# A change to a kernel

A Trainium2 kernel in raw Bass. Each change is traced through the code before it is run; then its result is given, and at the end why.

## The inputs

From the reference program:

~~~python
kernel_name = 'mk_xattn_seq_d2_seqx_r2_9c2c71'
~~~

The reference program's inputs, by name, type and shape:

~~~text
x: float32 [2, 1024, 512]
ctx_1024: float32 [2, 2048, 512]
mask_1x1xSxS_ik0: int32 [1, 1, 1024, 1024]
L0_xattn_Wq: float32 [512, 512]
L0_xattn_bq: float32 [512]
L0_xattn_Wk: float32 [512, 512]
L0_xattn_bk: float32 [512]
L0_xattn_Wv: float32 [512, 512]
L0_xattn_bv: float32 [512]
L0_xattn_Wo: float32 [512, 512]
L0_xattn_bo: float32 [512]
L0_xattn_W1: float32 [512, 2048]
L0_xattn_b1: float32 [2048]
L0_xattn_W2: float32 [2048, 512]
L0_xattn_b2: float32 [512]
L1_xattn_sa_qw: float32 [512, 512]
L1_xattn_sa_qb: float32 [512]
L1_xattn_sa_kw: float32 [512, 512]
L1_xattn_sa_kb: float32 [512]
L1_xattn_sa_vw: float32 [512, 512]
L1_xattn_sa_vb: float32 [512]
L1_xattn_sa_ow: float32 [512, 512]
L1_xattn_sa_ob: float32 [512]
L1_xattn_ca_qw: float32 [512, 512]
L1_xattn_ca_qb: float32 [512]
L1_xattn_ca_kw: float32 [512, 512]
L1_xattn_ca_kb: float32 [512]
L1_xattn_ca_vw: float32 [512, 512]
L1_xattn_ca_vb: float32 [512]
L1_xattn_ca_ow: float32 [512, 512]
L1_xattn_ca_ob: float32 [512]
L1_xattn_w1: float32 [512, 2048]
L1_xattn_b1: float32 [2048]
L1_xattn_w2: float32 [2048, 512]
L1_xattn_b2: float32 [512]
L1_xattn_g1: float32 [512]
L1_xattn_be1: float32 [512]
L1_xattn_g2: float32 [512]
L1_xattn_be2: float32 [512]
L1_xattn_g3: float32 [512]
L1_xattn_be3: float32 [512]
~~~

## The kernel

This version passes the check below. Parts that the changes do not touch are left out, as marked.

~~~python
from contextlib import ExitStack
import concourse.bass as bass
from concourse import mybir
F32 = mybir.dt.float32
F32R = mybir.dt.float32r
BF16 = mybir.dt.bfloat16
I32 = mybir.dt.int32
ALU = mybir.AluOpType
ACT = mybir.ActivationFunctionType
AX = mybir.AxisListType
P = 128
D = 512
KT = D // P
HEADS = 16
HD = D // HEADS
B = 2
SQ = 1024
CH = 512
RT = CH // P
UNITS = B * HEADS
# ... lines 21 to 24 left out
def ds(start, size):
    return bass.ds(start, size)
class Core:
# ... lines 28 to 34 left out
    def sbuf(self, name, shape, dtype=F32):
        return self.stack.enter_context(self.nc.sbuf_tensor(f"{self.tag}_{name}", shape, dtype))
    def psum(self, name, shape, dtype=F32):
        return self.stack.enter_context(self.nc.psum_tensor(f"{self.tag}_{name}", shape, dtype))
    def sem(self, name):
        self.sems.append(self.nc.alloc_semaphore(f"{self.tag}_{name}"))
        return self.sems[-1]
def row_bias(vector, parts=P):
# ... lines 43 to 58 left out
def project(nc, const, tag, src, chunks_per_batch, mats):
    CB = chunks_per_batch
# ... lines 61 to 64 left out
    with ExitStack() as stack:
        core = Core(nc, stack, tag)
# ... lines 67 to 94 left out
        def _(sp):
# ... lines 96 to 106 left out
            def load(c):
                sp.dma_start(x[:, c % 2], src[c * CH:(c + 1) * CH, :].rearrange("(r p) d -> p r d", p=P)).then_inc(
                    x_loaded[c % 2], 16)
# ... lines 110 to 133 left out
        def _(pe):
            with pe.Fori(0, B) as b:
                for j in range(CB):
                    c = b * CB + j
                    pe.wait_ge(x_loaded[j % 2], b * (CB // 2 * 16) + 16 * (j // 2 + 1))
                    for k in range(KT):
                        pe.wait_ge(x_done, c * KT + k + 1)
                        for r in range(RT):
                            turn = nc.tensor.transpose(ps_x[:, k % 2, r * P:(r + 1) * P],
# ... lines 143 to 145 left out
                    for m, mat in enumerate(mats):
                        pe.wait_ge(w_done, m + 1)
                        for g in range(4):
# ... lines 149 to 151 left out
                            for k in range(KT):
# ... lines 153 to 159 left out
                                for i, (stationary, moving) in enumerate(pairs):
                                    mm = nc.tensor.matmul(out, stationary, moving, start=(k == 0 and i == 0),
# ... lines 162 to 164 left out
        def _(act):
            for m in range(M):
                act.wait_ge(w_loaded[m], 32)
                nc.scalar.activation(w_hi[:, m], w_stage[:, m], ACT.Copy).then_inc(w_split, 1)
            with act.Fori(0, B) as b:
                for j in range(CB):
                    c = b * CB + j
                    for k in range(KT):
                        act.wait_ge(x_turned, c * KT + k + 1)
                        nc.scalar.activation(xT_hi[:, k, :], ps_x[:, k % 2, :], ACT.Copy).then_inc(x_hi_done, 1)
                    for i, m in enumerate(T_MATS):
                        for g in range(4):
                            act.wait_ge(y_ready, c * GROUPS + m * 4 + g + 1)
                            act.wait_ge(t_stored[g], c * (len(T_MATS) * 32) + (i + 1) * 32 - 16)
                            nc.scalar.activation(t_hi[:, g, :], ps_y[:, g, :], ACT.Identity,
                                                 bias=b_col[:, m, g:g + 1]).then_inc(t_hi_done, 1)
        @block.vector
        def _(dve):
            dve.sem_inc(x_done, 2)
            dve.sem_inc(y_done, 4)
# ... lines 185 to 187 left out
            with dve.Fori(0, B) as b:
                for j in range(CB):
                    c = b * CB + j
                    for k in range(KT):
                        dve.wait_ge(x_hi_done, c * KT + k + 1)
                        nc.vector.tensor_tensor(xT_lo[:, k, :], ps_x[:, k % 2, :], xT_hi[:, k, :].bitcast(F32),
                                                ALU.subtract).then_inc(x_done, 1)
                    for m, mat in enumerate(mats):
                        for g in range(4):
                            if mat[0] == "T":
                                dve.wait_ge(t_hi_done, c * TG + T_MATS.index(m) * 4 + g + 1)
                                nc.vector.scalar_tensor_tensor(out=t_lo[:, g, :], in0=ps_y[:, g, :], scalar=b_col[:, m, g:g + 1],
                                                               in1=t_hi[:, g, :].bitcast(F32), op0=ALU.add,
                                                               op1=ALU.subtract).then_inc(y_done, 1)
                            else:
                                v = V_MATS.index(m)
                                dve.wait_ge(y_ready, c * GROUPS + m * 4 + g + 1)
                                if g == 0:
                                    dve.wait_ge(v_stored[v], 16 * (c + 1))
# ... lines 207 to 246 stand in the diff
        q_live = core.sem("q_live")
        s_ready = core.sem("s_ready")
        s_done = core.sem("s_done")
        top_chain = core.sem("top_chain")
        parts_done = core.sem("parts_done")
        row_ready = core.sem("row_ready")
# ... lines 253 to 344 stand in the diff
                    if mask:
# ... lines 346 to 429 stand in the diff
                dve.wait_ge(top_chain, at + 2)
                nc.vector.tensor_tensor(rest[:, 0], top[:], parts[:, :, 0], ALU.subtract).then_inc(top_chain, 1)
                dve.wait_ge(top_chain, at + 3)
                nc.vector.tensor_copy(parts[:, :, 1], rest[:, 0]).then_inc(top_chain, 1)
                dve.wait_ge(top_chain, at + 4)
# ... lines 435 to 477 stand in the diff
        self.rows_ready, self.per_chunk, self.credit = rows_ready, per_chunk, credit
        self.g_row = core.sbuf("g_row", [P, D])
        self.s_row = core.sbuf("s_row", [P, D])
        self.stats = core.sbuf("stats", [P, RT, 6])
        self.mv = core.sbuf("mv", [P, RT, 2])
        self.eps = core.sbuf("eps", [P, 1])
        self.pace = core.sbuf("pace", [P, 8])
        self.std = core.sbuf("std", [P, RT])
        self.rstd = core.sbuf("rstd", [P, RT])
        self.loaded = core.sem("norm_loaded")
# ... lines 488 to 494 left out
        self.done = core.sem("norm_done")
    def sync_start(self, sp):
        sp.dma_start(self.g_row[:], row_bias(self.gain)).then_inc(self.loaded, 16)
        sp.dma_start(self.s_row[:], row_bias(self.shift)).then_inc(self.loaded, 16)
# ... lines 499 to 502 left out
    def vector(self, dve, y, c):
# ... lines 504 to 508 left out
        nc.vector.memset(self.pace[:], 0.0)
# ... lines 510 to 512 left out
        nc.vector.reciprocal(self.rstd[:], self.std[:]).then_inc(self.rstd_done, 1)
        dve.wait_ge(self.rstd_done, c + 1)
        for r in range(RT):
            nc.vector.tensor_scalar(y[:, r, :], y[:, r, :], self.mv[:, r, 0:1], self.rstd[:, r:r + 1], ALU.subtract,
                                    ALU.mult).then_inc(self.centred, 1)
    def scalar(self, act, c):
        act.wait_ge(self.var_done, c * RT + RT)
        self.nc.scalar.activation(self.std[:], self.mv[:, :, 1], ACT.Sqrt, bias=self.eps[:, 0:1]).then_inc(self.std_done, 1)
    def pool(self, pool, y, c):
        pool.wait_ge(self.loaded, 32)
        for r in range(RT):
            pool.wait_ge(self.centred, c * RT + r + 1)
# ... lines 525 to 531 stand in the diff
        w_stage = core.sbuf("w_stage", [P, KT, D])
        w_hi = core.sbuf("w_hi", [P, KT, D], F32R)
# ... lines 534 to 539 stand in the diff
        ps_y = core.psum("ps_y", [P, 8, CH])
        w_loaded = core.sem("w_loaded")
        b_loaded = core.sem("b_loaded")
        w_hi_done = core.sem("w_hi_done")
# ... lines 544 to 549 stand in the diff
        y_ready = core.sem("y_ready")
        y_done = core.sem("y_done")
        stored = [core.sem(f"stored{s}") for s in range(2)]
        row_norm = RowNorm(nc, core, *norm, y_done, RT, 8) if norm else None
# ... lines 554 to 567 stand in the diff
                        y_loaded[j], 16)
        @block.tensor
        def _(pe):
            with pe.Fori(0, B) as b:
                for j in range(CB):
                    c = b * CB + j
                    pe.wait_ge(w_done, 1)
                    pe.wait_ge(o_done, c + 1)
                    for r in range(RT):
                        pe.wait_ge(y_done, c * RT + r + 1)
                        rows = slice(r * P, (r + 1) * P)
                        for k in range(KT):
                            for i, (stationary, moving) in enumerate(((o_hi[:, j, k, rows], w_hi[:, k, :]),
                                                                      (o_hi[:, j, k, rows], w_lo[:, k, :]),
                                                                      (o_lo[:, j, k, rows], w_hi[:, k, :]))):
                                mm = nc.tensor.matmul(ps_y[:, j * RT + r, :], stationary, moving, start=(k == 0 and i == 0),
                                                      stop=(k == KT - 1 and i == 2))
                        mm.then_inc(y_ready, 1)
        @block.scalar
        def _(act):
            act.wait_ge(w_loaded, 16)
            nc.scalar.activation(w_hi[:], w_stage[:], ACT.Copy).then_inc(w_hi_done, 1)
            if norm:
# ... lines 591 to 597 stand in the diff
                        row_norm.scalar(act, b * CB + j)
        @block.vector
        def _(dve):
# ... lines 601 to 609 stand in the diff
                for j in range(CB):
                    c = b * CB + j
                    dve.wait_ge(biased, c + 1)
                    for r in range(RT):
                        dve.wait_ge(y_ready, c * RT + r + 1)
                        nc.vector.tensor_tensor(y[:, j, r, :], ps_y[:, j * RT + r, :], y[:, j, r, :], ALU.add).then_inc(y_done, 1)
                    if norm:
                        row_norm.vector(dve, y[:, j], c)
        @block.gpsimd
        def _(pool):
            pool.wait_ge(b_loaded, 16)
            with pool.Fori(0, B) as b:
                for j in range(CB):
                    pool.wait_ge(y_loaded[j], (b + 1) * 16)
                    nc.gpsimd.tensor_tensor(y[:, j], y[:, j], b_row[:].unsqueeze(1).broadcast_to([P, RT, D]), ALU.add).then_inc(
                        biased, 1)
                for j in range(CB):
                    c = b * CB + j
                    if norm:
                        row_norm.pool(pool, y[:, j], c)
                        pool.wait_ge(row_norm.done, (c + 1) * RT)
                    else:
                        pool.wait_ge(y_done, (c + 1) * RT + 8)
                    pool.dma_start(out[ds(pool.snap(c * CH), CH), :].rearrange("(r p) d -> p r d", p=P), y[:, j]).then_inc(stored[j], 16)
            for j in range(CB):
                pool.wait_ge(stored[j], B * 16)
def feed_forward(nc, const, tag, src, w1, b1, w2, b2, function, norm, out):
    CB = SQ // CH
    F = w1.shape[1]
    FT = F // P
    WP = 4
    HR = 3
    with ExitStack() as stack:
        core = Core(nc, stack, tag)
        w_stage = core.sbuf("w_stage", [P, 2, F])
        w1_hi = core.sbuf("w1_hi", [P, KT, F], F32R)
        w1_lo = core.sbuf("w1_lo", [P, KT, F], F32R)
        w2_hi = core.sbuf("w2_hi", [P, FT, D], F32R)
        w2_lo = core.sbuf("w2_lo", [P, FT, D], F32R)
        b1_col = core.sbuf("b1_col", [P, FT])
        b2_row = core.sbuf("b2_row", [P, D])
        y = core.sbuf("y", [P, 2, RT, D])
# ... lines 652 to 674 left out
        stored = [core.sem(f"stored{s}") for s in range(2)]
# ... lines 676 to 689 left out
        def _(sp):
# ... lines 691 to 695 left out
            def load_rows(b, j):
                row = (b * CB + j) * CH
# ... lines 698 to 701 left out
            for n in range(NP):
                if n >= 2:
                    sp.wait_ge(w_done, n - 1)
                at, _, _ = piece(n)
                to = w_stage[:, n % 2, :] if n < WP else w_stage[:, n % 2, :].rearrange("p (k d) -> p k d", d=D)
# ... lines 707 to 712 left out
        def _(pe):
            with pe.Fori(0, B) as b:
                for j in range(CB):
                    c = b * CB + j
                    pe.wait_ge(x_loaded[j], (b + 1) * 16)
                    for k in range(KT):
                        pe.wait_ge(x_done, c * KT + k + 1)
                        for r in range(RT):
                            turn = nc.tensor.transpose(ps_x[:, k % 2, r * P:(r + 1) * P], y[:, j, r, k * P:(k + 1) * P],
# ... lines 722 to 724 left out
                    def hidden(t):
# ... lines 726 to 728 left out
                        for k in range(KT):
                            for i, (stationary, moving) in enumerate(((w1_hi[:, k, cols], xT_hi[:, k, :]),
                                                                      (w1_lo[:, k, cols], xT_hi[:, k, :]),
                                                                      (w1_hi[:, k, cols], xT_lo[:, k, :]))):
                                mm = nc.tensor.matmul(ps_h[:, t % 2, :], stationary, moving, start=(k == 0 and i == 0),
# ... lines 734 to 809 left out
        def _(pool):
# ... lines 811 to 826 left out
def prepare_mask(nc, const, tag, mask, neg_out, negT_out, live_out):
    T = SQ // P
    with ExitStack() as stack:
        core = Core(nc, stack, tag)
        m_in = core.sbuf("m_in", [P, T, SQ], I32)
        off = core.sbuf("off", [P, T, SQ], BF16)
        neg = core.sbuf("neg", [P, T, SQ], BF16)
        negT = core.sbuf("negT", [P, T, SQ], BF16)
        all_off = core.sbuf("all_off", [P, T])
        live = core.sbuf("live", [P, T], BF16)
# ... lines 837 to 840 left out
        loaded = core.sem("loaded")
# ... lines 842 to 849 left out
        stored = core.sem("stored")
        block = stack.enter_context(nc.Block())
        @block.sync
        def _(sp):
# ... lines 854 to 862 left out
        def _(dve):
# ... lines 864 to 871 left out
            nc.vector.tensor_scalar(weight[:], all_off[:], 1.0, -NEG, ALU.add, ALU.mult).then_inc(live_done, 1)
            dve.wait_ge(live_done, 2)
            for t in range(T):
                nc.vector.tensor_scalar(neg[:, t, :], off[:, t, :], weight[:, t:t + 1], None, ALU.mult).then_inc(neg_done, 1)
        @block.tensor
        def _(pe):
            pe.wait_ge(live_done, 1)
            for t in range(T):
                mm = nc.tensor.matmul(ps_l[:, t, :], live[:, t:t + 1].broadcast_to([P, P]), const["identb"][:],
                                      start=True, stop=True)
            mm.then_inc(rows_ready, 1)
            pe.wait_ge(neg_done, T)
            for k in range(T):
                pe.wait_ge(negT_done, k + 1)
                for t in range(T):
                    turn = nc.tensor.transpose(ps_n[:, k % 4, t * P:(t + 1) * P], neg[:, t, k * P:(k + 1) * P],
                                               const["identb"][:])
                turn.then_inc(neg_turned, 1)
        @block.scalar
        def _(act):
            act.sem_inc(negT_done, 4)
            act.wait_ge(rows_ready, 1)
            nc.scalar.activation(live_row[:], ps_l[:], ACT.Copy).then_inc(rows_done, 1)
            for k in range(T):
                act.wait_ge(neg_turned, k + 1)
                nc.scalar.activation(negT[:, k, :], ps_n[:, k % 4, :], ACT.Copy).then_inc(negT_done, 1)
_INS = ["x", "ctx_1024", "mask_1x1xSxS_ik0"] + [f"L0_xattn_{n}" for n in
        ("Wq", "bq", "Wk", "bk", "Wv", "bv", "Wo", "bo", "W1", "b1", "W2", "b2")] + [f"L1_xattn_{n}" for n in
        ("sa_qw", "sa_qb", "sa_kw", "sa_kb", "sa_vw", "sa_vb", "sa_ow", "sa_ob", "ca_qw", "ca_qb", "ca_kw", "ca_kb",
         "ca_vw", "ca_vb", "ca_ow", "ca_ob", "w1", "b1", "w2", "b2", "g1", "be1", "g2", "be2", "g3", "be3")]
def build_program(nc, ins, out):
    x = ins["x"].rearrange("b s d -> (b s) d")
    context = ins["ctx_1024"].rearrange("b s d -> (b s) d")
    mask = ins["mask_1x1xSxS_ik0"].rearrange("a b q k -> (a b q) k")
# ... lines 906 to 908 left out
    SC = ins["ctx_1024"].shape[1]
    def dram(name, shape, dtype=F32):
        return nc.dram_tensor(name, shape, dtype).ap()
    def keys(name, s):
        return dram(f"{name}_hi", (B * D, s)), dram(f"{name}_lo", (B * D, s))
    k0, k2, k1 = keys("k0", SC), keys("k2", SC), keys("k1", SQ)
# ... lines 915 to 921 stand in the diff
    live = dram("live", (P, SQ))
    with ExitStack() as stack:
        const = {
            "ident": stack.enter_context(nc.sbuf_tensor("ident", [P, P], F32)),
            "identb": stack.enter_context(nc.sbuf_tensor("identb", [P, P], BF16)),
            "ones": stack.enter_context(nc.sbuf_tensor("ones", [P, HD], F32)),
        }
        make_identities(nc, const)
# ... lines 930 to 946 stand in the diff
    import concourse.bacc as _bacc
    from concourse import mybir as _mybir
    from concourse.bass_utils import run_bass_kernel_spmd as _run
    nc = _bacc.Bacc("TRN2", target_bir_lowering=False, num_devices=1)
    arrays, aps = {}, {}
    for name in _INS:
        a = _np.ascontiguousarray(inputs[name])
        arrays[f"in_{name}"] = a
        aps[name] = nc.dram_tensor(f"in_{name}", a.shape, _mybir.dt.from_np(a.dtype), kind="ExternalInput").ap()
    shape = tuple(inputs["x"].shape)
    out = nc.dram_tensor("out_rows", shape, F32, kind="ExternalOutput").ap()
# ... lines 958 to 960 left out
~~~

## The check

Each version is built for the chip and then run in the instruction-level simulator with its race detector on. The run must end, and the outputs must be finite and agree with the reference within bounds. A version can fail by a data race, a semaphore race, a deadlock, NaN or inf, wrong values, a read of memory that it has not written, or a refusal by the build. The simulator fills memory that was never written with NaN and refuses most reads of bytes that still belong to an earlier tile. The race detector takes semaphore waits and drains, with what follows from them, as order. Queue order serves between TensorE's matmuls and transposes, except in the row-tile case below; on another engine it does not order a compute instruction's write after an earlier compute instruction's read, whatever the distance. It also counts as data races, when nothing orders them, two engines on one PSUM bank and 32-partition quadrant, reads included; two matmuls from different row tiles of one tiling mode into one bank and quadrant; and two Pool instructions in which different Q7 cores both read or both write the same 16 partitions, the cores being counted from each operand's start partition. A wait on an engine's compute instruction covers its earlier compute instructions. Most reads of SBUF or PSUM bytes last written under another tensor's name are refused, padding included.

## Change 1, to the kernel above

~~~diff
--- before.py
+++ after.py
@@ -207,40 +207,57 @@
                                 nc.vector.tensor_tensor(v_out[:, v, :, g, :], ps_y[:, g, :].rearrange("p (h d) -> p h d", h=HEADS),
                                                         b_row[:, m, :].rearrange("p (h d) -> p h d", h=HEADS),
                                                         ALU.add).then_inc(y_done, 1)
-def attention(nc, const, tag, k_hi, k_lo, q_hi, q_lo, values, outT, mask=None):
+def attention(nc, const, tag, k_hi, k_lo, q_hi, q_lo, values, outT, sums, mask=None):
     S = k_hi.shape[1]
     KB = S // P
     QB = SQ // P
     HALVES = S // 1024
     NS = QB * HALVES
     SLOTS = 4
-    PR = 4
+    PR = 8
+    PAIRS = KB // 2
+    PAIR_SLOTS = 4
+    BLOCKS = KB // 4
     ROWS = 3 * HD + 3
-    AHEAD = ([1, 1, 2] * 4 + [0] * 4) if KB == 16 else [2, 1, 2, 1, 2, 0, 0, 0]
-    TURN = (13, 14) if KB == 16 else (6, 7)
-    assert sum(AHEAD) == NS and len(AHEAD) == KB
+    LEAD = 4
+    AHEAD = [1, 1, 0, 2] * BLOCKS
+    TURN = NS - LEAD + 1
+    assert sum(AHEAD) == NS and NS == KB
     LOADS = 7 * 16
+    LAST = UNITS - 1
+    LOOPS = UNITS // SLOTS - 1
+    uses, step_uses = [], []
+    for k in range(KB):
+        now = [("tile", n) for n in range(sum(AHEAD[:k]), sum(AHEAD[:k + 1]))] + ([("turn", 0)] if k == TURN else [])
+        step_uses.append([(len(uses) + x, use) for x, use in enumerate(now)])
+        uses += now
+    assert len(uses) == NS + 1 and all(kind == "tile" for kind, _ in uses[-2:])
+    PROLOGUE = NS + 1 + LEAD
     with ExitStack() as stack:
         core = Core(nc, stack, tag)
         k_st = core.sbuf("k_st", [P, SLOTS, S], F32R)
         q_st = core.sbuf("q_st", [P, SLOTS, SQ], F32R)
         v_sb = core.sbuf("v_sb", [P, SLOTS, KB, HD])
         prob = core.sbuf("prob", [P, PR, SQ])
-        mx = core.sbuf("mx", [P, NS])
+        pair = core.sbuf("pair", [P, PAIR_SLOTS, SQ])
+        mx = core.sbuf("mx", [P, 2, NS])
         top = core.sbuf("top", [P, QB])
         rest = core.sbuf("rest", [P, 2, QB])
         parts = core.sbuf("parts", [P, QB, 3], BF16)
-        recip = core.sbuf("recip", [P, 2, CH])
+        o_odd = core.sbuf("o_odd", [P, CH])
+        d_odd = core.sbuf("d_odd", [P, CH])
         o_sb = core.sbuf("o_sb", [P, 2, CH])
+        d_sb = core.sbuf("d_sb", [P, 2, CH])
         if mask:
             neg = core.sbuf("neg", [P, QB, S], BF16)
             negT = core.sbuf("negT", [P, KB, SQ], BF16)
             live = core.sbuf("live", [P, SQ])
             junk = core.sbuf("junk", [P, NS, S], BF16)
-            pace = core.sbuf("pace", [P, 8])
+            pace = core.sbuf("pace", [P, NS])
         ps_s = core.psum("ps_s", [P, 2, 2, CH])
         ps_t = core.psum("ps_t", [P, 2, CH])
-        ps_o = core.psum("ps_o", [P, 2, CH])
+        ps_o = core.psum("ps_o", [P, CH])
+        ps_d = core.psum("ps_d", [P, CH])
         loaded = [core.sem(f"loaded{s}") for s in range(SLOTS)]
         mask_loaded = core.sem("mask_loaded")
         minus_ones = core.sem("minus_ones")
@@ -253,92 +270,124 @@
         row_done = core.sem("row_done")
         t_ready = core.sem("t_ready")
         exp_done = core.sem("exp_done")
-        pv_done = core.sem("pv_done")
-        recip_done = core.sem("recip_done")
-        o_done = core.sem("o_done")
+        pair_done = core.sem("pair_done")
+        v_done = core.sem("v_done")
+        d_done = core.sem("d_done")
+        o_half = core.sem("o_half")
+        d_half = core.sem("d_half")
+        o_out = core.sem("o_out")
+        d_out = core.sem("d_out")
         stored = [core.sem(f"stored{s}") for s in range(2)]
         block = stack.enter_context(nc.Block())
+        def stream(i, s, n):
+            return i * (SLOTS * NS) + (s * NS + n)
         @block.sync
         def _(sp):
-            def load(u, slot, row, free=None):
+            def load(u, row, slot):
                 rows = ds(row, HD)
-                if free is not None:
-                    sp.wait_ge(pv_done, free)
                 for part, at in ((k_hi, 0), (k_lo, 1), (k_hi, 2)):
                     sp.dma_start(k_st[at * HD:(at + 1) * HD, slot, :].bitcast(F32), part[rows, :]).then_inc(loaded[slot], 16)
                 for part, at in ((q_hi, 0), (q_hi, 1), (q_lo, 2)):
                     sp.dma_start(q_st[at * HD:(at + 1) * HD, slot, :].bitcast(F32), part[rows, :]).then_inc(loaded[slot], 16)
                 sp.dma_start(v_sb[:, slot].rearrange("p k d -> p (k d)"),
                              values[ds(u, 1)].rearrange("u p f -> (u p) f")).then_inc(loaded[slot], 16)
-            def store(row, slot, ready):
-                sp.wait_ge(o_done, ready)
+            def store(u, row, slot, i, s):
+                sp.wait_ge(o_out, i * SLOTS + (s + 1 + 1))
+                sp.wait_ge(d_out, i * SLOTS + (s + 1 + 1))
                 for half in range(2):
-                    sp.dma_start(outT[ds(row, HD), half * CH:(half + 1) * CH],
-                                 o_sb[half * HD:(half + 1) * HD, slot % 2, :]).then_inc(stored[slot % 2], 16)
+                    queries = slice(half * CH, (half + 1) * CH)
+                    sp.dma_start(outT[ds(row, HD), queries], o_sb[half * HD:(half + 1) * HD, slot % 2, :]).then_inc(
+                        stored[slot % 2], 16)
+                    sp.dma_start(sums[ds(u, 1), queries], d_sb[half * HD:half * HD + 1, slot % 2, :]).then_inc(
+                        stored[slot % 2], 16)
             for slot in range(2):
-                sp.sem_inc(stored[slot], 32)
+                sp.sem_inc(stored[slot], 64)
             for slot in range(SLOTS):
-                load(slot, slot, slot * HD)
+                load(slot, slot * HD, slot)
                 if mask and slot == 0:
                     sp.dma_start(live[:], mask[2]).then_inc(mask_loaded, 16)
                     sp.dma_start(neg[:], mask[0]).then_inc(mask_loaded, 16)
                     sp.dma_start(negT[:], mask[1]).then_inc(mask_loaded, 16)
-            with sp.Fori(0, UNITS // SLOTS - 1) as i:
+            with sp.Fori(0, LOOPS) as i:
                 for slot in range(SLOTS):
-                    u = sp.snap(i * SLOTS + slot + SLOTS)
-                    row = sp.snap((i * SLOTS + slot + SLOTS) * HD)
-                    done = sp.snap((i * SLOTS + slot) * HD)
-                    load(u, slot, row, PR + (i * SLOTS + slot + 1) * KB)
-                    store(done, slot, i * SLOTS + slot + 1 + 2)
-            last = UNITS // SLOTS - 1
+                    u_out, row_out = sp.snap(i * SLOTS + slot), sp.snap((i * SLOTS + slot) * HD)
+                    u_in, row_in = sp.snap(i * SLOTS + slot + SLOTS), sp.snap((i * SLOTS + slot + SLOTS) * HD)
+                    sp.wait_ge(v_done, i * (SLOTS * PAIRS) + ((slot + 1) * PAIRS + PR // 2))
+                    load(u_in, row_in, slot)
+                    store(u_out, row_out, slot, i, slot)
             for slot in range(SLOTS):
-                store((last * SLOTS + slot) * HD, slot, last * SLOTS + slot + 1 + 2)
+                u = LOOPS * SLOTS + slot
+                store(u, u * HD, slot, LOOPS, slot)
             for slot in range(2):
-                sp.wait_ge(stored[slot], 32 + UNITS // 2 * 32)
+                sp.wait_ge(stored[slot], 64 + UNITS // 2 * 64)
         @block.gpsimd
         def _(pool):
-            def wipe(i, slot):
-                pool.wait_ge(loaded[slot], (i + 1) * LOADS)
+            def wipe(i, s):
+                slot = s % SLOTS
+                pool.wait_ge(loaded[slot], (i + s // SLOTS + 1) * LOADS)
                 nc.gpsimd.tensor_tensor(q_st[0:3 * HD, slot, :], q_st[0:3 * HD, slot, :].bitcast(F32), live[0:3 * HD, :],
                                         ALU.mult).then_inc(q_live, 1)
+            def add_pairs(i, s):
+                for p in range(PAIRS):
+                    pool.wait_ge(exp_done, i * (SLOTS * KB) + (s * KB + 2 * p + 2 + 1))
+                    if p % 2 == 0:
+                        pool.wait_ge(d_done, i * (SLOTS * BLOCKS) + (s * BLOCKS + p // 2 + 1))
+                    nc.gpsimd.tensor_tensor(pair[:, p % PAIR_SLOTS, :], prob[:, 2 * p % PR, :], prob[:, (2 * p + 1) % PR, :],
+                                            ALU.add).then_inc(pair_done, 1)
+            def unit(i, s):
+                if mask and not (isinstance(i, int) and i * SLOTS + s + 2 > LAST):
+                    wipe(i, s + 2)
+                add_pairs(i, s)
+            pool.sem_inc(pair_done, PR // 2)
             if mask:
                 pool.wait_ge(mask_loaded, 48)
-                for slot in range(SLOTS):
-                    wipe(0, slot)
-                with pool.Fori(0, UNITS // SLOTS - 1) as i:
-                    for slot in range(SLOTS):
-                        wipe(i + 1, slot)
+                wipe(0, 0)
+                wipe(0, 1)
+            unit(0, 0)
+            with pool.Fori(0, LOOPS) as i:
+                for s in range(1, SLOTS + 1):
+                    unit(i, s)
+            for s in range(1, SLOTS):
+                unit(LOOPS, s)
         @block.tensor
         def _(pe):
-            def first_pass(i, slot, n):
-                qb, half = n // HALVES, n % HALVES
+            def first_pass(at, i, s, n):
+                slot, qb, half = s % SLOTS, n // HALVES, n % HALVES
                 if n == 0:
-                    pe.wait_ge(loaded[slot], (i + 1) * LOADS)
+                    pe.wait_ge(loaded[slot], (i + (s // SLOTS + 1)) * LOADS)
                     if mask:
-                        pe.wait_ge(q_live, i * SLOTS + slot + 1)
-                pe.wait_ge(s_done, i * (SLOTS * NS) + slot * NS + n + 1)
+                        pe.wait_ge(q_live, i * SLOTS + (s + 1))
                 for j in range(2):
-                    mm = nc.tensor.matmul(ps_s[:, n % 2, j, :], q_st[0:3 * HD, slot, qb * P:(qb + 1) * P],
+                    mm = nc.tensor.matmul(ps_s[:, at, j, :], q_st[0:3 * HD, slot, qb * P:(qb + 1) * P],
                                           k_st[0:3 * HD, slot, half * 1024 + j * CH:half * 1024 + (j + 1) * CH],
                                           start=True, stop=True)
                 mm.then_inc(s_ready, 1)
-            def turn_maxima(i, slot, half):
-                if half == 0:
-                    pe.wait_ge(parts_done, i * SLOTS + slot + 1)
-                    pe.wait_ge(o_done, i * SLOTS + slot + 1)
-                else:
-                    pe.wait_ge(row_done, i * (2 * SLOTS) + 2 * slot + 1)
-                for q in range(QB // 2):
-                    mm = nc.tensor.matmul(ps_o[0:3, slot % 2, q * P:(q + 1) * P], parts[:, half * (QB // 2) + q, :],
+            def turn_maxima(at, i, s):
+                pe.wait_ge(parts_done, i * SLOTS + (s + 1))
+                for q in range(QB):
+                    mm = nc.tensor.matmul(ps_s[0:3, at, q // 4, q % 4 * P:(q % 4 + 1) * P], parts[:, q, :],
                                           const["identb"][:], start=True, stop=True)
                 mm.then_inc(row_ready, 1)
-            def second_pass(i, slot, k):
+            def use_tile(i, s, x, use):
+                kind, n = use
+                ahead = 1 if kind == "turn" else 1 + (LEAD + n) // NS
+                if isinstance(i, int) and i * SLOTS + s + ahead > LAST:
+                    return
+                before, period = (uses[x - 2], s) if x >= 2 else (uses[x - 2], s - 1)
+                if before[0] == "turn":
+                    pe.wait_ge(row_done, i * SLOTS + (period + 2))
+                else:
+                    pe.wait_ge(s_done, stream(i, period + 1, LEAD + before[1] + 1))
+                at = (PROLOGUE + s * (NS + 1) + x) % 2
+                if kind == "turn":
+                    turn_maxima(at, i, s + 1)
+                else:
+                    first_pass(at, i, s + ahead, (LEAD + n) % NS)
+            def second_pass(i, s, k):
+                slot = s % SLOTS
                 if k == 0:
-                    pe.wait_ge(minus_ones, SLOTS)
-                    pe.wait_ge(row_done, i * (2 * SLOTS) + 2 * slot + 2)
-                    if mask:
-                        pe.wait_ge(mask_loaded, 48)
-                pe.wait_ge(exp_done, i * (SLOTS * KB) + slot * KB + k + 1)
+                    pe.wait_ge(row_done, i * SLOTS + (s + 1))
+                pe.wait_ge(exp_done, i * (SLOTS * KB) + (s * KB + k + 1))
                 for j in range(2):
                     mm = nc.tensor.matmul(ps_t[:, j, :], k_st[0:ROWS, slot, k * P:(k + 1) * P],
                                           q_st[0:ROWS, slot, j * CH:(j + 1) * CH], start=True, stop=not mask)
@@ -346,84 +395,120 @@
                         mm = nc.tensor.matmul(ps_t[:, j, :], const["identb"][:], negT[:, k, j * CH:(j + 1) * CH],
                                               start=False, stop=True)
                 mm.then_inc(t_ready, 1)
-            def weigh_values(i, slot, k):
-                pe.wait_ge(exp_done, i * (SLOTS * KB) + slot * KB + k + 1 + 1)
-                if k == 0:
-                    pe.wait_ge(o_done, i * SLOTS + slot + 1)
-                for tile, (left, half) in enumerate(((v_sb[:, slot, k, :], 0), (v_sb[:, slot, k, :], 1),
-                                                     (const["ones"][:], 0), (const["ones"][:], 1))):
-                    mm = nc.tensor.matmul(ps_o[tile * HD:(tile + 1) * HD, slot % 2, :], left,
-                                          prob[:, k % PR, half * CH:(half + 1) * CH], start=(k == 0), stop=(k == KB - 1))
-                mm.then_inc(pv_done, 1)
-            def unit(i, slot, before, after):
-                nxt = None if not after else (i, slot + 1) if slot + 1 < SLOTS else (i + 1, 0)
-                n = 0
+            def four_at_once(out, operands, first, last, done):
+                for tile in range(4):
+                    left, right = operands[tile // 2]
+                    half = tile % 2
+                    mm = nc.tensor.matmul(out[tile * HD:(tile + 1) * HD, :], left, right[:, half * CH:(half + 1) * CH],
+                                          start=first, stop=last)
+                mm.then_inc(done, 1)
+            def weigh_values(i, s, p):
+                slot = s % SLOTS
+                pe.wait_ge(exp_done, i * (SLOTS * KB) + (s * KB + 2 * p + 2 + 1))
+                if p == 0:
+                    pe.wait_ge(o_out, i * SLOTS + (s + 1))
+                four_at_once(ps_o, [(v_sb[:, slot, k, :], prob[:, k % PR, :]) for k in (2 * p, 2 * p + 1)],
+                             p == 0, p == PAIRS - 1, v_done)
+            def sum_up(i, s, m):
+                pe.wait_ge(pair_done, i * (SLOTS * PAIRS) + (s * PAIRS + 2 * m + 2 + PR // 2))
+                if m == 0:
+                    pe.wait_ge(d_out, i * SLOTS + (s + 1))
+                four_at_once(ps_d, [(const["ones"][:], pair[:, p % PAIR_SLOTS, :]) for p in (2 * m, 2 * m + 1)],
+                             m == 0, m == BLOCKS - 1, d_done)
+            def unit(i, s, first=False):
                 for k in range(KB):
-                    for _ in range(AHEAD[k]):
-                        if nxt:
-                            first_pass(*nxt, n)
-                        n += 1
-                    second_pass(i, slot, k)
-                    if k > 0:
-                        weigh_values(i, slot, k - 1)
-                    elif before:
-                        weigh_values(*before, KB - 1)
-                    if nxt and k in TURN:
-                        turn_maxima(*nxt, TURN.index(k))
-            pe.sem_inc(pv_done, PR)
-            for n in range(NS):
-                first_pass(0, 0, n)
-            turn_maxima(0, 0, 0)
-            turn_maxima(0, 0, 1)
-            with pe.Fori(0, UNITS // SLOTS - 1) as i:
-                for slot in range(SLOTS):
-                    unit(i, slot, (i, slot - 1) if slot else None, True)
-                weigh_values(i, SLOTS - 1, KB - 1)
-            last = UNITS // SLOTS - 1
-            for slot in range(SLOTS):
-                unit(last, slot, (last, slot - 1) if slot else None, slot + 1 < SLOTS)
-            weigh_values(last, SLOTS - 1, KB - 1)
+                    for x, use in step_uses[k]:
+                        use_tile(i, s, x, use)
+                    second_pass(i, s, k)
+                    if k % 2 == 0 and k > 0:
+                        weigh_values(i, s, k // 2 - 1)
+                    elif k % 4 == 1 and k > 1:
+                        sum_up(i, s, k // 4 - 1)
+                    elif k == 0 and not first:
+                        weigh_values(i, s - 1, PAIRS - 1)
+                    elif k == 1 and not first:
+                        sum_up(i, s - 1, BLOCKS - 1)
+            pe.sem_inc(v_done, PR // 2)
+            pe.sem_inc(d_done, PAIR_SLOTS // 2)
+            for x in range(PROLOGUE):
+                if x == NS:
+                    turn_maxima(x % 2, 0, 0)
+                else:
+                    n = x - (x > NS)
+                    if x == NS + 2:
+                        pe.wait_ge(row_done, 1)
+                    elif x >= 2:
+                        pe.wait_ge(s_done, n - 1 if x != NS + 1 else NS)
+                    first_pass(x % 2, 0, n // NS, n % NS)
+            pe.wait_ge(minus_ones, SLOTS)
+            if mask:
+                pe.wait_ge(mask_loaded, 48)
+            unit(0, 0, first=True)
+            with pe.Fori(0, LOOPS) as i:
+                for s in range(1, SLOTS + 1):
+                    unit(i, s)
+            for s in range(1, SLOTS):
+                unit(LOOPS, s)
+            weigh_values(LOOPS, SLOTS - 1, PAIRS - 1)
+            sum_up(LOOPS, SLOTS - 1, BLOCKS - 1)
         @block.scalar
         def _(act):
-            def exps(i, slot, k):
-                act.wait_ge(t_ready, i * (SLOTS * KB) + slot * KB + k + 1)
-                act.wait_ge(pv_done, i * (SLOTS * KB) + slot * KB + k + 1)
+            def exps(i, s, k):
+                act.wait_ge(t_ready, i * (SLOTS * KB) + (s * KB + k + 1))
+                if k % 2 == 0:
+                    act.wait_ge(v_done, i * (SLOTS * PAIRS) + (s * PAIRS + k // 2 + 1))
+                    act.wait_ge(pair_done, i * (SLOTS * PAIRS) + (s * PAIRS + k // 2 + 1))
                 nc.scalar.activation(prob[:, k % PR, :], ps_t[:].rearrange("p a b -> p (a b)"), ACT.Exp,
                                      scale=SCALE).then_inc(exp_done, 1)
-            def maxima(i, slot, half):
-                act.wait_ge(row_ready, i * (2 * SLOTS) + 2 * slot + half + 1)
-                nc.scalar.activation(q_st[3 * HD:ROWS, slot, half * CH:(half + 1) * CH], ps_o[0:3, slot % 2, :],
+            def maxima(at, i, s):
+                act.wait_ge(row_ready, i * SLOTS + (s + 1))
+                nc.scalar.activation(q_st[3 * HD:ROWS, s % SLOTS, :], ps_s[0:3, at].rearrange("p a b -> p (a b)"),
                                      ACT.Copy).then_inc(row_done, 1)
-            def unit(i, slot, after):
-                nxt = None if not after else (i, slot + 1) if slot + 1 < SLOTS else (i + 1, 0)
+            def odd_values(i, s):
+                act.wait_ge(v_done, i * (SLOTS * PAIRS) + ((s + 1) * PAIRS + PR // 2))
+                act.wait_ge(o_out, i * SLOTS + (s + 1))
+                nc.scalar.activation(o_odd[0:2 * HD, :], ps_o[2 * HD:4 * HD, :], ACT.Copy).then_inc(o_half, 1)
+            def odd_sums(i, s):
+                act.wait_ge(d_done, i * (SLOTS * BLOCKS) + ((s + 1) * BLOCKS + PAIR_SLOTS // 2))
+                act.wait_ge(d_out, i * SLOTS + (s + 1))
+                nc.scalar.activation(d_odd[0:2 * HD, :], ps_d[2 * HD:4 * HD, :], ACT.Copy).then_inc(d_half, 1)
+            def unit(i, s, first=False):
                 for k in range(KB):
-                    exps(i, slot, k)
-                    if nxt and k in TURN:
-                        maxima(*nxt, TURN.index(k))
+                    exps(i, s, k)
+                    if k == 1 and not first:
+                        odd_values(i, s - 1)
+                    if k == 2 and not first:
+                        odd_sums(i, s - 1)
+                    if k == TURN and not (isinstance(i, int) and i * SLOTS + s + 1 > LAST):
+                        at = (PROLOGUE + s * (NS + 1) + uses.index(("turn", 0))) % 2
+                        maxima(at, i, s + 1)
             act.sem_inc(exp_done, 1)
-            maxima(0, 0, 0)
-            maxima(0, 0, 1)
-            with act.Fori(0, UNITS // SLOTS - 1) as i:
-                for slot in range(SLOTS):
-                    unit(i, slot, True)
-            for slot in range(SLOTS):
-                unit(UNITS // SLOTS - 1, slot, slot + 1 < SLOTS)
+            maxima(NS % 2, 0, 0)
+            unit(0, 0, first=True)
+            with act.Fori(0, LOOPS) as i:
+                for s in range(1, SLOTS + 1):
+                    unit(i, s)
+            for s in range(1, SLOTS):
+                unit(LOOPS, s)
+            odd_values(LOOPS, SLOTS - 1)
+            odd_sums(LOOPS, SLOTS - 1)
         @block.vector
         def _(dve):
             CHAIN = 5
-            def tile_max(i, slot, n):
-                dve.wait_ge(s_ready, i * (SLOTS * NS) + slot * NS + n + 1)
-                tile = ps_s[:, n % 2].rearrange("p a b -> p (a b)")
+            def tile_max(at, i, s, n):
+                dve.wait_ge(s_ready, stream(i, s, n + 1))
+                tile = ps_s[:, at].rearrange("p a b -> p (a b)")
+                to = mx[:, s % 2, n:n + 1]
                 if mask:
                     nc.vector.memset(pace[:, n:n + 1], 0.0)
                     nc.vector.tensor_tensor_reduce(out=junk[:, n, :], in0=tile, in1=neg[:, n, :], scale=1.0, scalar=LOWEST,
-                                                   op0=ALU.add, op1=ALU.max, accum_out=mx[:, n:n + 1]).then_inc(s_done, 1)
+                                                   op0=ALU.add, op1=ALU.max, accum_out=to).then_inc(s_done, 1)
                 else:
-                    nc.vector.reduce_max(mx[:, n:n + 1], tile, AX.X).then_inc(s_done, 1)
-            def split_maxima(i, slot):
-                at = i * (SLOTS * CHAIN) + slot * CHAIN
-                dve.wait_ge(s_done, i * (SLOTS * NS) + (slot + 1) * NS + 2)
-                halves = mx[:].rearrange("p (q h) -> p q h", h=HALVES)
+                    nc.vector.reduce_max(to, tile, AX.X).then_inc(s_done, 1)
+            def split_maxima(i, s):
+                at = i * (SLOTS * CHAIN) + s * CHAIN
+                dve.wait_ge(s_done, stream(i, s, NS))
+                halves = mx[:, s % 2].rearrange("p (q h) -> p q h", h=HALVES)
                 nc.vector.tensor_tensor(top[:], halves[:, :, 0], halves[:, :, HALVES - 1], ALU.max).then_inc(top_chain, 1)
                 dve.wait_ge(top_chain, at + 1)
                 nc.vector.tensor_copy(parts[:, :, 0], top[:]).then_inc(top_chain, 1)
@@ -435,43 +520,50 @@
                 nc.vector.tensor_tensor(rest[:, 1], rest[:, 0], parts[:, :, 1], ALU.subtract).then_inc(top_chain, 1)
                 dve.wait_ge(top_chain, at + 5)
                 nc.vector.tensor_copy(parts[:, :, 2], rest[:, 1]).then_inc(parts_done, 1)
-            def normalise(i, slot):
-                n = i * SLOTS + slot + 1
-                dve.wait_ge(pv_done, PR + n * KB)
-                nc.vector.reciprocal(recip[0:2 * HD, slot % 2, :], ps_o[2 * HD:4 * HD, slot % 2, :]).then_inc(recip_done, 1)
-                dve.wait_ge(recip_done, n)
-                dve.wait_ge(stored[slot % 2], i * (SLOTS // 2 * 32) + slot // 2 * 32 + 32)
-                nc.vector.tensor_tensor(o_sb[0:2 * HD, slot % 2, :], ps_o[0:2 * HD, slot % 2, :], recip[0:2 * HD, slot % 2, :],
-                                        ALU.mult).then_inc(o_done, 1)
-            def unit(i, slot, before, after):
-                nxt = None if not after else (i, slot + 1) if slot + 1 < SLOTS else (i + 1, 0)
-                n = 0
+            def outputs(i, s):
+                slot = s % 2
+                dve.wait_ge(o_half, i * SLOTS + (s + 1))
+                dve.wait_ge(stored[slot], i * (SLOTS // 2 * 64) + (s // 2 * 64 + 64))
+                nc.vector.tensor_tensor(o_sb[0:2 * HD, slot, :], ps_o[0:2 * HD, :], o_odd[0:2 * HD, :], ALU.add).then_inc(o_out, 1)
+            def outputs_sums(i, s):
+                dve.wait_ge(d_half, i * SLOTS + (s + 1))
+                nc.vector.tensor_tensor(d_sb[0:2 * HD, s % 2, :], ps_d[0:2 * HD, :], d_odd[0:2 * HD, :], ALU.add).then_inc(d_out, 1)
+            def use_tile(i, s, x, use):
+                kind, n = use
+                ahead = 1 if kind == "turn" else 1 + (LEAD + n) // NS
+                if kind == "turn" or (isinstance(i, int) and i * SLOTS + s + ahead > LAST):
+                    return
+                tile_max((PROLOGUE + s * (NS + 1) + x) % 2, i, s + ahead, (LEAD + n) % NS)
+                if (LEAD + n) % NS == NS - 1:
+                    split_maxima(i, s + ahead)
+            def unit(i, s, first=False):
                 for k in range(KB):
-                    for _ in range(AHEAD[k]):
-                        if nxt:
-                            tile_max(*nxt, n)
-                        n += 1
-                    if k == 1 and before:
-                        normalise(*before)
-                    if nxt and n == NS and AHEAD[k]:
-                        split_maxima(*nxt)
-            dve.sem_inc(s_done, 2)
-            dve.sem_inc(o_done, 2)
+                    for x, use in step_uses[k]:
+                        use_tile(i, s, x, use)
+                    if k == 1 and not first:
+                        outputs(i, s - 1)
+                    if k == 3 and not first:
+                        outputs_sums(i, s - 1)
+            dve.sem_inc(o_out, 1)
+            dve.sem_inc(d_out, 1)
             for slot in range(SLOTS):
                 nc.vector.memset(k_st[3 * HD:ROWS, slot, :].bitcast(F32), -1.0).then_inc(minus_ones, 1)
             if mask:
                 dve.wait_ge(mask_loaded, 48)
-            for n in range(NS):
-                tile_max(0, 0, n)
-            split_maxima(0, 0)
-            with dve.Fori(0, UNITS // SLOTS - 1) as i:
-                for slot in range(SLOTS):
-                    unit(i, slot, (i, slot - 1) if slot else None, True)
-                normalise(i, SLOTS - 1)
-            last = UNITS // SLOTS - 1
-            for slot in range(SLOTS):
-                unit(last, slot, (last, slot - 1) if slot else None, slot + 1 < SLOTS)
-            normalise(last, SLOTS - 1)
+            for x in range(PROLOGUE):
+                n = x - (x > NS)
+                if x != NS:
+                    tile_max(x % 2, 0, n // NS, n % NS)
+                    if n == NS - 1:
+                        split_maxima(0, 0)
+            unit(0, 0, first=True)
+            with dve.Fori(0, LOOPS) as i:
+                for s in range(1, SLOTS + 1):
+                    unit(i, s)
+            for s in range(1, SLOTS):
+                unit(LOOPS, s)
+            outputs(LOOPS, SLOTS - 1)
+            outputs_sums(LOOPS, SLOTS - 1)
 class RowNorm:
     def __init__(self, nc, core, gain, shift, rows_ready, per_chunk, credit):
         self.nc, self.gain, self.shift = nc, gain, shift
@@ -525,7 +617,7 @@
             self.nc.gpsimd.tensor_tensor(y[:, r, :], y[:, r, :], self.g_row[:], ALU.mult).then_inc(self.gained, 1)
             pool.wait_ge(self.gained, c * RT + r + 1)
             self.nc.gpsimd.tensor_tensor(y[:, r, :], y[:, r, :], self.s_row[:], ALU.add).then_inc(self.done, 1)
-def close_attention(nc, const, tag, oT, w, bias, residual, norm, out):
+def close_attention(nc, const, tag, oT, sums, over_sums, w, bias, residual, norm, out):
     CB = SQ // CH
     with ExitStack() as stack:
         core = Core(nc, stack, tag)
@@ -534,6 +626,8 @@
         w_lo = core.sbuf("w_lo", [P, KT, D], F32R)
         b_row = core.sbuf("b_row", [P, D])
         o_in = core.sbuf("o_in", [P, 2, KT, CH])
+        over = core.sbuf("over", [P, 2, KT, CH])
+        sums_in = core.sbuf("sums_in", [P, 2, UNITS * SQ // P])
         o_hi = core.sbuf("o_hi", [P, 2, KT, CH], F32R)
         o_lo = core.sbuf("o_lo", [P, 2, KT, CH], F32R)
         y = core.sbuf("y", [P, 2, RT, D])
@@ -544,6 +638,11 @@
         w_done = core.sem("w_done")
         o_loaded = [core.sem(f"o_loaded{s}") for s in range(2)]
         y_loaded = [core.sem(f"y_loaded{s}") for s in range(2)]
+        sums_loaded = core.sem("sums_loaded")
+        over_done = core.sem("over_done")
+        over_stored = core.sem("over_stored")
+        over_loaded = [core.sem(f"over_loaded{s}") for s in range(2)]
+        o_divided = core.sem("o_divided")
         o_hi_done = core.sem("o_hi_done")
         o_done = core.sem("o_done")
         biased = core.sem("biased")
@@ -554,14 +653,25 @@
         block = stack.enter_context(nc.Block())
         @block.sync
         def _(sp):
+            flat = [a.rearrange("u (a f) -> (u a) f", a=P // UNITS) for a in (sums, over_sums)]
+            sp.dma_start(sums_in[:, 0, :], flat[0]).then_inc(sums_loaded, 16)
             sp.dma_start(w_stage[:], w.rearrange("(k p) n -> p k n", p=P)).then_inc(w_loaded, 16)
             sp.dma_start(b_row[:], row_bias(bias)).then_inc(b_loaded, 16)
             if norm:
                 row_norm.sync_start(sp)
+            sp.wait_ge(over_done, 1)
+            sp.dma_start(flat[1], sums_in[:, 1, :]).then_inc(over_stored, 16)
+            sp.wait_ge(over_stored, 16)
             for b in range(B):
                 for j in range(CB):
                     if b > 0:
                         sp.wait_ge(stored[j], b * 16)
+                    for k in range(KT):
+                        for h in range(P // HD):
+                            unit = b * HEADS + k * (P // HD) + h
+                            sp.dma_start(over[h * HD:(h + 1) * HD, j, k, :],
+                                         over_sums[unit:unit + 1, j * CH:(j + 1) * CH].broadcast_to([HD, CH])).then_inc(
+                                             over_loaded[j], 16)
                     sp.dma_start(o_in[:, j], oT[b * D:(b + 1) * D, j * CH:(j + 1) * CH].rearrange("(k p) q -> p k q", p=P)).then_inc(
                         o_loaded[j], 16)
                     sp.dma_start(y[:, j], residual[(b * CB + j) * CH:(b * CB + j + 1) * CH, :].rearrange("(r p) d -> p r d", p=P)).then_inc(
@@ -591,7 +701,7 @@
                 row_norm.scalar_start(act)
             with act.Fori(0, B) as b:
                 for j in range(CB):
-                    act.wait_ge(o_loaded[j], (b + 1) * 16)
+                    act.wait_ge(o_divided, b * CB + j + 1)
                     nc.scalar.activation(o_hi[:, j], o_in[:, j], ACT.Copy).then_inc(o_hi_done, 1)
                 for j in range(CB):
                     if norm:
@@ -601,9 +711,15 @@
             dve.sem_inc(y_done, 8)
             if norm:
                 row_norm.vector_start(dve)
+            dve.wait_ge(sums_loaded, 16)
+            nc.vector.reciprocal(sums_in[:, 1, :], sums_in[:, 0, :]).then_inc(over_done, 1)
             dve.wait_ge(w_hi_done, 1)
             nc.vector.tensor_tensor(w_lo[:], w_stage[:], w_hi[:].bitcast(F32), ALU.subtract).then_inc(w_done, 1)
             with dve.Fori(0, B) as b:
+                for j in range(CB):
+                    dve.wait_ge(o_loaded[j], (b + 1) * 16)
+                    dve.wait_ge(over_loaded[j], (b + 1) * (16 * HEADS))
+                    nc.vector.tensor_tensor(o_in[:, j], o_in[:, j], over[:, j], ALU.mult).then_inc(o_divided, 1)
                 for j in range(CB):
                     dve.wait_ge(o_hi_done, b * CB + j + 1)
                     nc.vector.tensor_tensor(o_lo[:, j], o_in[:, j], o_hi[:, j].bitcast(F32), ALU.subtract).then_inc(o_done, 1)
@@ -915,7 +1031,8 @@
     q0, q1, q2 = keys("q0", SQ), keys("q1", SQ), keys("q2", SQ)
     v0, v2 = (dram(n, (UNITS, P, SC // P * HD)) for n in ("v0", "v2"))
     v1 = dram("v1", (UNITS, P, SQ // P * HD))
-    o0, o1, o2 = (dram(n, (B * D, SQ)) for n in ("o0", "o1", "o2"))
+    o0, o1, o2 = ((dram(n, (B * D, SQ)), dram(f"{n}_sums", (UNITS, SQ))) for n in ("o0", "o1", "o2"))
+    over = [dram(f"over_sums{n}", (UNITS, SQ)) for n in range(3)]
     rows = [dram(f"rows{n}", (B * SQ, D)) for n in range(4)]
     T = SQ // P
     neg, negT = dram("neg", (P, T, SQ), BF16), dram("negT", (P, T, SQ), BF16)
@@ -930,17 +1047,17 @@
         project(nc, const, "ctx0", context, SC // CH, [("T", p["Wk"], p["bk"], *k0), ("V", p["Wv"], p["bv"], v0)])
         project(nc, const, "ctx2", context, SC // CH, [("T", t["ca_kw"], t["ca_kb"], *k2), ("V", t["ca_vw"], t["ca_vb"], v2)])
         project(nc, const, "query0", x, SQ // CH, [("T", p["Wq"], p["bq"], *q0)])
-        attention(nc, const, "attn0", *k0, *q0, v0, o0)
-        close_attention(nc, const, "close0", o0, p["Wo"], p["bo"], x, None, rows[0])
+        attention(nc, const, "attn0", *k0, *q0, v0, *o0)
+        close_attention(nc, const, "close0", *o0, over[0], p["Wo"], p["bo"], x, None, rows[0])
         feed_forward(nc, const, "ff0", rows[0], p["W1"], p["b1"], p["W2"], p["b2"], ACT.Gelu_apprx_tanh, None, rows[1])
         prepare_mask(nc, const, "mask", mask, neg, negT, live)
         project(nc, const, "self", rows[1], SQ // CH, [("T", t["sa_qw"], t["sa_qb"], *q1), ("T", t["sa_kw"], t["sa_kb"], *k1),
                                                        ("V", t["sa_vw"], t["sa_vb"], v1)])
-        attention(nc, const, "attn1", *k1, *q1, v1, o1, (neg, negT, live))
-        close_attention(nc, const, "close1", o1, t["sa_ow"], t["sa_ob"], rows[1], (t["g1"], t["be1"]), rows[2])
+        attention(nc, const, "attn1", *k1, *q1, v1, *o1, (neg, negT, live))
+        close_attention(nc, const, "close1", *o1, over[1], t["sa_ow"], t["sa_ob"], rows[1], (t["g1"], t["be1"]), rows[2])
         project(nc, const, "query2", rows[2], SQ // CH, [("T", t["ca_qw"], t["ca_qb"], *q2)])
-        attention(nc, const, "attn2", *k2, *q2, v2, o2)
-        close_attention(nc, const, "close2", o2, t["ca_ow"], t["ca_ob"], rows[2], (t["g2"], t["be2"]), rows[3])
+        attention(nc, const, "attn2", *k2, *q2, v2, *o2)
+        close_attention(nc, const, "close2", *o2, over[2], t["ca_ow"], t["ca_ob"], rows[2], (t["g2"], t["be2"]), rows[3])
         feed_forward(nc, const, "ff1", rows[3], t["w1"], t["b1"], t["w2"], t["b2"], ACT.Relu, (t["g3"], t["be3"]), out_rows)
 def kernel(**inputs):
     import numpy as _np
~~~

### Trace

1. Hunks in order.
- Attention setup: PR 4 to 8, new `pair` [P,4,SQ], `mx` two deep, `o_odd`, `d_odd`, `d_sb`; `ps_o` cut to one bank, `ps_d` added; `AHEAD`, `TURN`, `uses`, `PROLOGUE` rebuilt with `LEAD = 4`.
- Semaphores: `pair_done`, `v_done`, `d_done`, `o_half`, `d_half`, `o_out`, `d_out` replace `pv_done`, `recip_done`, `o_done`.
- SP: stores now also write `sums`; `stored` counts 64 per unit.
- Pool: `add_pairs` and a `wipe` two units ahead.
- PE: score tiles and the turned maxima share `ps_s`; values and sums are separate.
- ACT: `odd_values`, `odd_sums`, and `maxima` reading `ps_s`.
- DVE: `outputs`, `outputs_sums`, tile maxima in the new order; `dve.sem_inc(s_done, 2)` is removed.
- `close_attention`: reciprocal of the sums, DRAM round trip, broadcast, multiply. `build_program` passes the new tensors.

2. PSUM space. `ps_s` is 2*2*512*4 = 8 KiB, four banks; `ps_t` two, `ps_o` one, `ps_d` one: eight in all, 16 KiB, which the Trainium skill's PSUM page gives per partition. SBUF for S=2048 without mask is about 32+16+8+32+16+12 KiB, far below the limit; with the mask at S=1024 about 148 KiB.

3. Does `prob` get overwritten early? `v_done` starts at 4. `exps` at even k waits for `s*PAIRS + k//2 + 1`, which means pair k//2-4 has been weighed; the same holds for `pair_done`, also starting at 4. With eight slots, pair g reuses the slots of pair g-4. The two waits in `exps` close this for both readers, PE and Pool.

4. Does `pair` get overwritten early? `d_done` starts at 2; Pool waits at even p for `s*BLOCKS + p//2 + 1`, so block p//2-2 is summed, and that block read slots p-4 and p-3. PE waits `2*m + 2 + PR//2` before reading pairs 2m and 2m+1. Ordered.

5. Outputs. `four_at_once` puts the even operand in partitions 0–63 and the odd one in 64–127. ACT copies 64–127 to `o_odd` after the full `v_done`, DVE waits `o_half` before reading `ps_o`, and PE waits `o_out >= s+1` before the next unit. ACT waits the same value before rewriting `o_odd`. Sums follow the same shape with `d_half` and `d_out`. For stores, four DMAs add 64; unit 2 waits for 128, that is 64 initial plus unit 0's store. Both `o_sb` and `d_sb` are covered, because `outputs` precedes `outputs_sums` on DVE.

6. Loads. SP reloads a slot after `v_done` reaches `(slot+1)*PAIRS + 4`, which PE reaches after that unit's last weighing, at the next unit's k=0. Units ahead by two need loads issued two units earlier, so steady progress holds. DVE chain buffers: each step after the first waits on `top_chain`, and `parts` is rewritten only after `s_ready` from PE instructions issued behind the previous turn. That is ordered too.

7. The `ps_s` rotation, by hand for KB=8. `AHEAD = [1,1,0,2,1,1,0,2]`, `TURN = 8-4+1 = 5`. Steps give k0: tile 0; k1: tile 1; k3: tiles 2,3; k4: tile 4; k5: tile 5 and the turn; k7: tiles 6,7. So `uses` is 0,1,2,3,4,5,turn,6,7 with the turn at x=6. Tile n is score tile (4+n)%8 of unit s+1 for n≤3 and of unit s+2 for n≥4.

8. Prologue: x=0..7 are tiles of unit 0, x=8 the turn, x=9..12 tiles 0..3 of unit 1. Waits: x=2 needs `s_done >= 1` (tile 0), x=9 needs 8, x=10 needs `row_done >= 1`, x=11 has n=10 and needs 9, x=12 needs 10. All name the occupant two uses back. `s_done` now starts at 0, so these are plain tile counts.

9. First unit, s=0, x=0: `uses[-2]` is tile 6, period -1, wait `0*8+4+6+1 = 11`, which is the prologue's n=10. Correct. The turn, x=6: `before = uses[4]`, tile 4, period 0, wait `8+4+4+1 = 17`, the first tile of unit 2. DVE processes it at its own k4. A middle trip, i=3, s=2: the wait is `3*32 + 3*8 + 9 = 129`, the first tile of unit 16, produced in unit 14 at k4. Holds.

10. The tail: does a wait name a use that was skipped? Python-int units are s=1,2,3 with LOOPS=7, units 29, 30, 31. Unit 29: n≥4 targets unit 31, kept. Unit 30 (s=2): n=0..3 target unit 31 and are kept; n=4,5 have ahead 2, target 32 > LAST=31, and return. The turn has ahead 1: `28+2+1 = 31`, not above LAST, so it proceeds. Its lines run `before, period = (uses[x - 2], s)` with x=6, giving ("tile", 4) and period 2, and then `pe.wait_ge(s_done, stream(i, period + 1, LEAD + before[1] + 1))` = `7*32 + 3*8 + 9 = 257`.

11. How high can `s_done` climb? Its only increments are in `tile_max`. DVE: the prologue gives 8+4 = 12; units 0..29 give 8 each, 240, total 252; unit 30 gives n=0..3, total 256; unit 31 gives none. DVE's `use_tile` skips n=4 by the same LAST test. The maximum is 256, and the removed `sem_inc(s_done, 2)` adds nothing. PE waits for 257.

12. Does KB=16 escape? There `TURN = 13`, the tiles through k12 are 0..12, k13 adds 13 and the turn at x=14; `uses[12]` is tile 12, with (4+12)//16 = 1, so ahead 2, again skipped in unit 30. The wait is `7*64 + 3*16 + 17 = 513` against 32*16 = 512 tiles. The same shortfall of one, so the length of the context does not matter.

13. Consequence: PE stops before `turn_maxima` for unit 31. `row_ready` never reaches 32, so ACT stalls in `maxima`; PE's later second passes never issue, and Pool, DVE and SP run dry behind it.

14. Remaining places, briefly. In `close_attention` the reciprocal is DVE SBUF to SBUF; the DRAM write of `over_sums` is followed by `sp.wait_ge(over_stored, 16)` before the broadcast reads; 16 loads per j match `16 * HEADS`; `over` is rewritten only after `stored[j]`. `flat` is 128 by 256, matching `sums_in`. These close, and they come after the first attention anyway.

15. Weighing: no race or illegal operand found before the tail. The unreachable count is met in `attn0` at unit 30 and holds on every schedule, since it is arithmetic on one semaphore. The forecast is a hang in the first attention, with PE waiting on `s_done`.

Verdict before the run: it deadlocks (chance of passing: 3 in 100).

### Result

The version deadlocked.

~~~text
DeadlockException: Deadlock detected!
simulate(): machine quiescent with 7 timeline(s) still parked — deadlock:
  The program has branches, so an instruction said to be still to come may never run.
  Core 0: PE is stuck at I-4953 (EventSemaphore, just before kernel.py:368): attn0_s_done (Sem110) is 512 and must be >= 513. Everything found on this core that adds to it has run; DVE I-6352 (TensorReduce, kernel.py:507) is the last in program order.
  Core 0: PL is stuck at I-3489 (EventSemaphore, just before kernel.py:335): attn0_exp_done (Sem116) is 494 and must be >= 495. ACT I-5711 (Activation, kernel.py:461) would add 1, but ACT is stuck at it; 18 more instructions would add to it.
  Core 0: SP is stuck at I-3230 (EventSemaphore, just before kernel.py:299): attn0_o_out (Sem122) is 31 and must be >= 32. DVE I-6367 (TensorTensor, kernel.py:527) would add 1, but comes 1 instruction after I-6366, where DVE is stuck; 1 more instruction would add to it.
  Core 0: ACT is stuck at I-5711 (Activation, kernel.py:461): attn0_t_ready (Sem115) is 493 and must be >= 494. PE I-4964 (Matmult, kernel.py:392) would add 1, but comes 10 instructions after I-4953, where PE is stuck; 18 more instructions would add to it.
  Core 0: DVE is stuck at I-6366 (EventSemaphore, just before kernel.py:527): attn0_o_half (Sem120) is 30 and must be >= 31. ACT I-5728 (Activation, kernel.py:470) would add 1, but comes 9 instructions after I-5711, where ACT is stuck; 1 more instruction would add to it.
~~~

## Trying a fix

Steps 10 to 12 found this fault. PE is stuck before `attn0_s_done` reaches 513, with 512 there: step 12's KB=16 count for the turn in unit 30, where tile 12 was skipped. The stalls of ACT, PL, DVE and SP follow from it.

~~~diff
--- before.py
+++ after.py
@@ -377,5 +377,5 @@
                 if before[0] == "turn":
                     pe.wait_ge(row_done, i * SLOTS + (period + 2))
-                else:
+                elif not (isinstance(i, int) and i * SLOTS + period + 1 + (LEAD + before[1]) // NS > LAST):
                     pe.wait_ge(s_done, stream(i, period + 1, LEAD + before[1] + 1))
                 at = (PROLOGUE + s * (NS + 1) + x) % 2
~~~

The wait now goes only where its tile is skipped by the same LAST test. The last turn still waits for `parts_done` 32, which DVE raises after all 512 tile maxima, or 256 at KB=8, so the real last reader of that half of `ps_s` is covered. No space or other count changes. The remaining risk is a fault hidden behind the stall, in the final drain, the masked attention or `close_attention`. Chance of passing: 87 in 100.

The patched version passed the check.

The run confirms that the count was the only fault the check finds; the patched version was not run on a chip. The patch cures it: the wait is dropped only where its tile was skipped, and `parts_done` 32 still orders the last turn after DVE's reads of `ps_s`. It gives up no overlap and no part of the change, and no other printed wait needs the same mending.

## Why change 1 failed

A wait must not exceed the total of increments, which here come only from `tile_max`. That rule comes from the code. Before the change the turned maxima went to `ps_o`, and each of PE's waits on `s_done` stood in `first_pass` itself, so a skipped tile took its own wait with it. A chip would hang too, which the Trainium skill's page on debugging hangs lists as an unsatisfiable wait; not run there.

The trace in hindsight. Steps 10 to 12 decided it, and they hold for both lengths of the context.

Step 13 is false for one engine: "so ACT stalls in `maxima`". ACT never gets that far; it is stuck in `exps` of k = 13, with `t_ready` 493 and 494 wanted, because PE's second pass 13 sits behind the blocked turn. `row_ready` indeed stays below 32, as a consequence.

The patched version passed, so the check finds no fault in the accesses that steps 2 to 9 and 14 closed.

To carry over. When a software pipeline skips work past the last unit, check each later wait that names a skipped use, and compare its value with the total of increments, for every unit whose look-ahead reaches past the end.
